# A change to a kernel

A Trainium2 kernel in Tile. Each change is traced through the code before it is run; then its result is given, and at the end why.

## The inputs

From the reference program:

~~~python
kernel_name = 'mk_sandwich_d1_jaxref_r8_0d89ff'
~~~

The reference program's inputs, by name, type and shape:

~~~text
L0_attn_x: float32 [16, 256, 128]
L0_attn_w_qkv: float32 [128, 384]
L0_attn_w_out: float32 [128, 128]
L0_attn_b_out: float32 [128]
L0_ffn_ln1_w: float32 [2, 128]
L0_ffn_ln1_b: float32 [2, 128]
L0_ffn_ln2_w: float32 [2, 128]
L0_ffn_ln2_b: float32 [2, 128]
L0_ffn_wq: float32 [2, 128, 128]
L0_ffn_wk: float32 [2, 128, 128]
L0_ffn_wv: float32 [2, 128, 128]
L0_ffn_wo: float32 [2, 128, 128]
L0_ffn_bq: float32 [2, 128]
L0_ffn_bk: float32 [2, 128]
L0_ffn_bv: float32 [2, 128]
L0_ffn_bo: float32 [2, 128]
L0_ffn_gate_w: float32 [2, 128, 8]
L0_ffn_gate_b: float32 [2, 8]
L0_ffn_e_w1: float32 [2, 8, 128, 512]
L0_ffn_e_b1: float32 [2, 8, 512]
L0_ffn_e_w2: float32 [2, 8, 512, 128]
L0_ffn_e_b2: float32 [2, 8, 128]
~~~

## The kernel

This version passes the check below. Parts that the changes do not touch are left out, as marked.

~~~python
import math
from contextlib import ExitStack
import concourse.bass as bass
import concourse.tile as tile
from concourse import mybir
from concourse.masks import make_identity
from concourse._compat import with_exitstack
F32 = mybir.dt.float32
F32R = mybir.dt.float32r
BF16 = mybir.dt.bfloat16
I32 = mybir.dt.int32
AF = mybir.ActivationFunctionType
ALU = mybir.AluOpType
AX = mybir.AxisListType
PSUM = bass.MemoryType.PSUM
B, T, D = 16, 256, 128
H, HD = 16, 8
L, E, DFF = 2, 8, 512
P = 128
NF = DFF // P
EPS = 1e-5
SCALE = 1.0 / math.sqrt(HD)
NEG = -(2.0 ** 100)
# ... lines 24 to 33 stand in the diff
C_BV = C_BK + 1 + L
NVEC = C_BV + L
R_BOUT, R_BO = 0, D
# ... lines 37 to 46 stand in the diff
def sandwich_kernel(
    ctx: ExitStack,
    tc: tile.TileContext,
    x: bass.AP,
    vecs: bass.AP,
    rows: bass.AP,
    wqk: bass.AP,
    wvo: bass.AP,
    gw: bass.AP,
    w_tok: bass.AP,
    w_seq: bass.AP,
    cuts: bass.AP,
    out: bass.AP,
):
    nc = tc.nc
    const = ctx.enter_context(tc.tile_pool(name="const", bufs=1))
    work = ctx.enter_context(tc.tile_pool(name="work", bufs=2))
    small = ctx.enter_context(tc.tile_pool(name="small", bufs=4))
    ps_s = ctx.enter_context(tc.tile_pool(name="ps_s", bufs=1, space=PSUM))
    ps_a = ctx.enter_context(tc.tile_pool(name="ps_a", bufs=1, space=PSUM))
    ps_m = ctx.enter_context(tc.tile_pool(name="ps_m", bufs=2, space=PSUM))
    dram = ctx.enter_context(tc.tile_pool(name="dram", bufs=1, space=bass.MemoryType.DRAM))
    z = [const.tile([P, 2, D], F32, name=f"z_{b}") for b in range(B)]
    hT2 = [const.tile([P, 2 * T], F32, name=f"hT2_{g}") for g in range(B // 2)]
# ... lines 71 to 81 stand in the diff
        nc.sync.dma_start(t, x[b].rearrange("(i p) d -> p i d", p=P))
        return t
    x0 = {b: load_x(b, "x0", 6) for b in range(2)}
    wqk_sb = const.tile([P, 3, 2, P], F32, name="wqk_sb")
    wvo_sb = const.tile([P, 3, 2, D], F32, name="wvo_sb")
    vec = const.tile([P, NVEC], F32, name="vec")
    row = const.tile([P, NROW], F32, name="row")
    gw_sb = const.tile([P, L, E], F32, name="gw_sb")
    nc.scalar.dma_start(wqk_sb[:, 0], wqk[0])
    cuts_sb = work.tile([4, 2, T], F32, tag="pT", name="cuts_sb", bufs=4)
    nc.scalar.dma_start(cuts_sb, cuts)
    nc.scalar.dma_start(vec, vecs)
    ident = const.tile([P, P], F32, name="ident")
    make_identity(nc, ident)
    nhalf = const.tile([P, 4], F32, name="nhalf")
    nc.gpsimd.memset(nhalf, -0.5)
    masks = [const.tile([P, 4, 64], BF16, name=name) for name in ("mask_q", "mask_k")]
    def make_mask(m):
        full = work.tile([P, 4, P], BF16, tag="an", name=f"full_{m}")
        nc.gpsimd.memset(full, 0.0)
        way = 1 - 2 * m
# ... lines 103 to 138 left out
    before = const.tile([P, P], F32, name="before")
    euler = const.tile([P, 1], F32, name="euler")
    zeros = work.tile([P, 4 * D], F32, tag="w1", name="zeros", bufs=3)
# ... lines 142 to 178 left out
    def stats(mv, src, tag):
        for i in range(mv.shape[1]):
            st = small.tile([P, 6], F32, tag="st", name=f"st_{tag}_{i}")
            nc.vector.bn_stats(st, src[:, i])
            nc.vector.bn_aggr(mv[:, i], st)
    def rsqrt_of(mv, tag):
        n = mv.shape[1]
        rs = small.tile([P, n], F32, tag=f"rs{n}", name=f"rs_{tag}")
        root(rs, mv)
        return rs
    def root(rs, mv):
        nc.gpsimd.tensor_scalar(rs, mv[:, :, 1], EPS, None, ALU.add)
        nc.gpsimd.tensor_tensor(rs, rs, nhalf[:, 0 : mv.shape[1]], ALU.pow)
    def scaled(eng, dst, src, mv, rs):
        for i in range(src.shape[1]):
            eng.tensor_scalar(
                dst[:, i], src[:, i], mv[:, i, 0:1], rs[:, i : i + 1], ALU.subtract, ALU.mult
# ... lines 196 to 203 stand in the diff
    TILES = [(None, 0), (0, 0), (0, 2), (None, 4), (0, 4), (0, 6)]
    def ruled(s, m, nj, o):
        for c in range(2):
            for a in range(NA):
                h = slice(64 * a, 64 * a + 64)
                nc.tensor.matmul(
                    s[:, a, :, o + 64 * c : o + 64 * c + 64], pick[h, c], masks[m][h, 0:nj],
                    start=(c == 0), stop=False, skip_group_check=True,
                )
    def scores_max(n, i, mx, tag):
        u, j0 = TILES[n]
# ... lines 215 to 222 stand in the diff
        for j in range(nj):
            for a in range(NA):
                rows_a = slice(64 * a, 64 * a + ROWMAX)
                qs = q[rows_a, j0 + j, 0:P] if u is None else q[rows_a, j0 + j, P:]
                ks = k[rows_a, j0 + j, 0:P] if u is None else k[rows_a, j0 + j]
# ... lines 228 to 230 left out
        nc.vector.tensor_reduce(
            mx[:, 0 if u is None else 1, :, j0 : j0 + nj], s, AX.X, ALU.max
        )
    def scores_exp(n, i, tag, last):
        u, j0 = TILES[n]
        nj = 4 if u is None else 2
        q, k = qk_rows[i % NQ][:, :, 0], qk_rows[i % NQ][:, :, 1]
        sc = ps_s.tile([P, NA, 512], F32, tag=f"s{1 + n % 2 if last else 2}", name=f"s2_{tag}")
        s = sc.rearrange("p a (j q) -> p a j q", j=nj)
        ruled(s, 1, nj, 0)
        for j in range(nj):
            for a in range(NA):
                rows_a = slice(64 * a, 64 * a + ROWMAX + 2)
# ... lines 244 to 251 left out
    def weighted(n, b, p, av, first):
# ... lines 253 to 256 left out
        for j in range(nj):
            for a in range(NA):
# ... lines 259 to 265 left out
                first.add(c)
    LEAD = 10
    NT = len(TILES)
    EARLY, MAIN, LATE = 0, 1, 2
    class Plan:
        def __init__(self):
            self.steps, self.shift = [], 0
        def put(self, slot, fn, phase=LATE):
            self.steps.append((slot + self.shift, phase, len(self.steps), fn))
        def emit(self):
            with tc.manual_schedule():
                for _, _, _, fn in sorted(self.steps, key=lambda s: s[:3]):
                    fn()
    def plan_norm(plan, s, src, dst, tag, eng=None):
        st = {}
        def first():
            st["mv"] = moments(2, tag)
            stats(st["mv"], src(), tag)
        def second():
# ... lines 285 to 291 stand in the diff
        def normed(k):
            if k == 0:
                st["xn"] = work.tile([P, 4, D], F32, tag="xn", name=f"xn_{i}", bufs=1)
            return st["xn"][:, 2 * k : 2 * k + 2]
        def transpose():
            st["pt"] = transposed([st["xn"][:, k] for k in range(4)], f"i{i}")
        def to_hT():
            st["hT"] = work.tile([P, 2 * T], F32, tag="hT", name=f"hT_{i}")
            hT_of(st["hT"], st["pt"])
        def project(w):
            if w == 1:
                st["hl"] = work.tile([P, 4, 2, T], F32, tag="hl", name=f"hl_{i}", bufs=1)
            if i == 0 and w == 0:
                st["pp", w] = ps_a.tile([P, 2, T], F32, tag="a", name=f"pp_{i}_{w}")
            else:
                st["pp", w] = ps_m.tile([P, 2, T], F32, tag="p", name=f"pp_{i}_{w}", bufs=1)
            nc.tensor.matmul(st["pp", w], wqk_sb[:, a, w], st["hT"], start=True, stop=True)
# ... lines 309 to 311 left out
        def high(w):
            nc.scalar.activation(
                st["hl"][:, 2 * w].bitcast(F32R), st["pp", w], AF.Identity, bias=bias(w)
            )
        def low(w):
            nc.vector.scalar_tensor_tensor(
                st["hl"][:, 2 * w + 1], st["pp", w], bias(w), st["hl"][:, 2 * w],
                ALU.add, ALU.subtract,
            )
        def place(k, n):
            q, kk = n // 2, 2 + n % 2
            nc.sync.dma_start(
                qk_rows[(i + k) % NQ][n : P : 8].bitcast(F32),
                st["hl"][:, q : kk + 1 : kk - q, k],
            )
        def values():
            st["pv"] = ps_m.tile([P, 4, D], F32, tag="m", name=f"pv_{i}")
# ... lines 329 to 333 left out
        def to_va():
            v = va[g % NV]
            for r in range(2):
                nc.scalar.copy(
                    v[:, :, 8 * r : 8 * r + 8, 16 * r : 16 * r + 16 : 2],
                    st["pv"][:, :, 64 * r : 64 * r + 64].rearrange("p i (h d) -> p i h d", d=HD),
# ... lines 340 to 348 stand in the diff
                    plan, s0 - 34, lambda k=k: sources(k), lambda k=k: normed(k), f"i{i}_{k}",
                    nc.vector,
# ... lines 351 to 362 stand in the diff
        for n in range(4):
            plan.put(t + n // 2, lambda n=n: place(0, n), (LATE, EARLY)[n // 2])
            plan.put(t + 2 + n // 2, lambda n=n: place(1, n), (LATE, EARLY)[n // 2])
        plan.put(s0 - 2, values)
        plan.put(s0 - 1, to_va, EARLY)
    def plan_sequence(plan, i, a, b, tag, after):
        s0 = NT * i
        st = {}
        first = set()
        def maximum(n):
            if n == 0:
                st["mx"] = small.tile([P, 2, NA, NJ], F32, tag="mx", name=f"mx_{tag}")
            scores_max(n, i, st["mx"], f"{tag}_{n}")
        def transpose_max():
            st["pm"] = ps_m.tile([P, 512], F32, tag="m", name=f"pm_{tag}")
# ... lines 378 to 395 left out
        def evict():
            st["at"] = work.tile([P, 2, T], F32, tag="at", name=f"at_{tag}")
# ... lines 398 to 403 left out
        def inverse():
# ... lines 405 to 408 left out
        def spread():
# ... lines 410 to 415 left out
        def divide():
            nc.gpsimd.tensor_tensor(st["y"], st["y"], st["r"], ALU.mult)
        def project_out():
            po = ps_m.tile([P, 512], F32, tag="m", name=f"po_{tag}")
            for k in range(2):
                nc.tensor.matmul(
                    po[:, k * D : (k + 1) * D], st["y"][:, k * P : (k + 1) * P], wvo_sb[:, a, 1],
                    start=True, stop=True,
                )
            st["po"] = po[:, 0 : 2 * D].rearrange("p (k d) -> p k d", k=2)
        def products(n):
            if n == 0:
                st["av"] = ps_a.tile([P, 2, T], F32, tag="a", name=f"av_{tag}")
            for k in (n, n + 1):
                weighted(k, b, st["p", k], st["av"], first)
        for n in range(NT):
            plan.put(s0 - LEAD + n, lambda n=n: maximum(n), MAIN)
            plan.put(s0 + n, lambda n=n: exps(n), MAIN)
        for n in range(0, NT, 2):
            plan.put(s0 + n + 3, lambda n=n: products(n))
        plan.put(s0 + NT - LEAD, transpose_max)
        plan.put(s0 + NT - LEAD + 1, high_max, EARLY)
# ... lines 438 to 448 stand in the diff
        st = {}
        def stile(k, name, width=1):
            st[name, k] = small.tile(
                [P, n, width], F32, tag=f"{name}{k}_{n}", name=f"{name}{k}_{tag}", bufs=1
            )
            return st[name, k]
        def largest(k):
            src = st["rest", 0] if k else lg
            mk, tmp = stile(k, "mk"), stile(k, "tmp", E)
            nc.vector.tensor_reduce(mk, src, AX.X, ALU.max)
            nc.vector.tensor_tensor(tmp, src, mk.to_broadcast([P, n, E]), ALU.is_equal)
            nc.vector.tensor_tensor(tmp, tmp, io, ALU.mult)
        def place(k):
            nc.vector.tensor_reduce(pos[:, :, k : k + 1], st["tmp", k], AX.X, ALU.min)
            nc.vector.tensor_tensor(
                oh[k], io, pos[:, :, k : k + 1].to_broadcast([P, n, E]), ALU.is_equal
            )
            if k == 0:
                rest = stile(0, "rest", E)
                nc.vector.scalar_tensor_tensor(rest, oh[0], -BIG, lg, ALU.mult, ALU.add)
# ... lines 469 to 480 left out
    def attention_0(plan):
        def after(plan, s, b, po):
            st = {}
            def bias():
                st["x"] = load_x(b, "xr", 2)
                st["ao"] = work.tile([P, 2, D], F32, tag="ao", name=f"ao_{b}")
                bo = row[:, R_BOUT : R_BOUT + D].unsqueeze(1).to_broadcast([P, 2, D])
                nc.vector.tensor_tensor(st["ao"], po(), bo, ALU.add)
            def an():
                st["an"] = work.tile([P, 2, D], F32, tag="an", name=f"an_{b}")
                return st["an"]
            def residual():
                nc.gpsimd.tensor_tensor(st["an"], st["x"], st["an"], ALU.add)
                nc.sync.dma_start(x1_dram[b], st["an"])
            plan.put(s, bias)
            plan_norm(plan, s + 1, lambda: st["ao"], an, f"a{b}")
            plan.put(s + 3, residual)
            plan_norm(plan, s + 4, lambda: st["an"], lambda: z[b], f"z{b}")
        for g in range(B // 2):
# ... lines 500 to 502 left out
            for b in (2 * g, 2 * g + 1):
                if b + 4 < B:
                    def load(b=b):
                        x0[b + 4] = load_x(b + 4, "x0", 6)
                    plan.put(NT * 2 * g - 26 + 2 * (b % 2), load)
                plan_sequence(plan, b, 0, b, f"0_{b}", after)
    def layer_attention(plan, l, i0, finish):
# ... lines 510 to 520 left out
        first = 18 + 6 * l - plan.shift
# ... lines 522 to 524 left out
        def to_hT(dst, pt):
# ... lines 526 to 529 left out
        def after(plan, s, b, po):
            st = {}
            g, k = divmod(b, 2)
            h = hT2[g][:, k * T : (k + 1) * T]
            def residual():
                nc.vector.tensor_tensor(z[b], z[b], po(), ALU.add)
            def zn():
                st["zn"] = work.tile([P, 2, D], F32, tag="x0", name=f"zn{l}_{b}", bufs=6)
                zns[b] = st["zn"]
                return st["zn"]
            def transpose():
                st["pt"] = transposed([st["zn"][:, k] for k in range(2)], f"c{l}_{b}")
            def affine():
                nc.scalar.activation(
                    h, st["pt"], AF.Identity,
                    bias=vec[:, C_LN2B + l : C_LN2B + l + 1],
                    scale=vec[:, C_LN2W + l : C_LN2W + l + 1], accum_out=hs[:, b : b + 1],
                )
# ... lines 548 to 555 stand in the diff
            def biased(k, g=g):
                zk = z[2 * g + k]
# ... lines 558 to 576 stand in the diff
                zt, st["y"][:, i], w_tok2[:, 2 * b + i // 2, i % 2 : i % 2 + 1], zt,
# ... lines 578 to 585 stand in the diff
            st["pg"] = ps_m.tile([P, 512], F32, tag="m", name=f"pg0_{b}")
            for k in range(2):
                nc.tensor.matmul(
                    st["pg"][:, k * E : (k + 1) * E], h[:, k * P : (k + 1) * P], gw_sb[:, 0],
                    start=True, stop=True,
                )
        def logits():
            gb = row[:, R_GB : R_GB + E].unsqueeze(1).to_broadcast([P, 2, E])
            nc.vector.tensor_tensor(
                lg_tok[:, 2 * b : 2 * b + 2],
                st["pg"][:, 0 : 2 * E].rearrange("p (k e) -> p k e", k=2), gb, ALU.add,
            )
# ... lines 598 to 615 stand in the diff
            return st["pos"]
        steps = top2(lg_tok[:, n], oh, w_tok2[:, n], pos(), f"t{g}")
        def both():
            st["m"] = small.tile([P, 4, E], F32, tag="both", name=f"both_{g}", bufs=2)
            nc.vector.tensor_tensor(st["m"], oh[0], oh[1], ALU.add)
        def rank():
            pr = ps_m.tile([P, 512], F32, tag="m", name=f"pr_{g}")
            st["pr"] = pr[:, 0 : 5 * E].rearrange("p (i e) -> p i e", e=E)
            nc.tensor.matmul(
                st["pr"][:, 0:4], before, st["m"], start=True, stop=False, skip_group_check=True
            )
            for i in range(4):
                nc.tensor.matmul(
                    st["pr"][:, i + 1 :], ones,
                    st["m"][:, i : i + 1].to_broadcast([P, 4 - i, E]),
                    start=False, stop=(i == 3), skip_group_check=True,
# ... lines 632 to 725 stand in the diff
        n = (W_2, NW - W_2)[i]
        t = work.tile([P, n], F32, tag=f"w{i}", name=f"w{i}_{tag}", bufs=3)
        nc.sync.dma_start(t, w[bass.ds(e, 1), :, W_2 * i : W_2 * i + n].squeeze(0))
        if i == 0:
            return t[:, 0:DFF], t[:, DFF:n]
        return t[:, 0 : NF * D].rearrange("p (f d) -> p f d", f=NF), t[:, NF * D : n]
    def plan_expert(plan, s, tag, w, number, h_of, done, ahead=5, last=None):
        st = {}
        def first():
# ... lines 735 to 741 stand in the diff
                        p, w1[:, f * P : (f + 1) * P], h_of(), start=True, stop=True
                    )
                for f, p in fs:
                    nc.scalar.activation(st["gs"][:, f], p, AF.Gelu, bias=b1[:, f : f + 1])
        def second():
            po = ps_a.tile([P, 4, D], F32, tag="a", name=f"pe_{tag}")
            st["po"] = po[:, 0:2] if last is None else [po[:, 0:1]]
            if last is not None:
                po2 = ps_m.tile([P, 4, D], F32, tag="p", name=f"pe2_{tag}", bufs=1)
                st["po"].append(po2[:, 0:1])
            for i in range(2):
                for f in range(NF):
                    nc.tensor.matmul(
                        po[:, i] if last is None else st["po"][i][:, 0],
                        st["gs"][:, f, i * P : (i + 1) * P], st["w2"][0][:, f],
                        start=(f == 0), stop=(f == NF - 1),
                    )
        def fetch_first():
            st["e"] = number()
# ... lines 761 to 767 stand in the diff
            plan.put(s + 2, lambda: last(st["w2"][1]))
# ... lines 769 to 795 stand in the diff
                    st["h"], st["pt"], AF.Identity,
                    bias=vec[:, C_LN2B : C_LN2B + 1], scale=vec[:, C_LN2W : C_LN2W + 1],
                )
# ... lines 799 to 809 stand in the diff
    ix_seq = const.tile([1, B, 2], I32, name="ix_seq")
    def finish_seq(plan, s, b, h):
        st = {}
        def spread():
            st["hb"] = work.tile([P, P], F32, tag="hb", name=f"hb_{b}")
            nc.gpsimd.tensor_scalar(st["hb"], ones, hs[:, b : b + 1], 1.0 / T, ALU.mult, ALU.mult)
        def gate():
            st["pg"] = ps_m.tile([P, 512], F32, tag="m", name=f"pg1_{b}")
            nc.tensor.matmul(st["pg"][:, 0:E], st["hb"], gw_sb[:, 1], start=True, stop=True)
        def logits():
            nc.vector.tensor_tensor(
                lg_seq[:, b], st["pg"][:, 0:E], row[:, R_GB + E : R_GB + 2 * E], ALU.add
            )
        plan.put(s, spread)
        plan.put(s + 6, gate)
        plan.put(s + 7, logits, EARLY)
        if b % 2:
            n = slice(b - 1, b + 1)
            oh = [
                small.tile([P, 2, E], F32, tag=f"oh{k}", name=f"oh{k}_{b}", bufs=1) for k in range(2)
            ]
            steps = top2(lg_seq[:, n], oh, we[:, n], pos_seq[:, n], f"s{b}")
# ... lines 832 to 835 left out
    def plan_seq(plan, s):
        for b in range(B):
            g, i = divmod(b, 2)
            out_st = {}
            def unit(b, k):
                tag = f"s{b}_{k}"
                def number():
# ... lines 843 to 875 left out
                end = u == 2 * B - 1
                plan_expert(
                    plan, s + 2 * u, tag, w_seq, number, lambda: h, halves if end else done,
                    21 if u < 3 else 5, bias if end else None,
# ... lines 880 to 882 left out
            def load(b=b, st=out_st):
                st["x"] = work.tile([P, 2, D], F32, tag="xr", name=f"x1_{b}", bufs=2)
                nc.sync.dma_start(st["x"], x1_dram[b])
            def o_of(b=b, st=out_st):
                st["o"] = work.tile([P, 2, D], F32, tag="an", name=f"o_{b}")
                return st["o"]
            def store(b=b, st=out_st):
                nc.gpsimd.tensor_tensor(st["o"], st["o"], st["x"], ALU.add)
                nc.gpsimd.dma_start(out[b].rearrange("(i p) d -> p i d", p=P), st["o"])
            t = s + 4 * b + 6
            plan.put(t - 4, load)
            if b < B - 1:
                plan_norm(plan, t, lambda b=b: z[b], o_of, f"o{b}")
                plan.put(t + 1, store)
# ... lines 897 to 916 stand in the diff
def kernel(**inputs):
    import numpy as np
    import concourse.bacc as bacc
    from concourse.bass_utils import run_bass_kernel_spmd
    a = {k.removeprefix("L0_"): np.asarray(v) for k, v in inputs.items()}
# ... lines 922 to 924 left out
    wq = np.stack([w_qkv[:, 0:D], *ffn("wq")])
    wk = np.stack([w_qkv[:, D : 2 * D], *ffn("wk")])
    wv = np.stack([w_qkv[:, 2 * D :], *ffn("wv")])
    wo = np.stack([a["attn_w_out"], *ffn("wo")])
    qk_order = np.arange(D).reshape(NA, NJ, HD).transpose(0, 2, 1).ravel()
    v_order = np.arange(D).reshape(NA, 2, 4, HD).transpose(1, 0, 2, 3).ravel()
    o_order = np.arange(D).reshape(NA, 2, 2, 2, HD).transpose(0, 3, 1, 4, 2).ravel()
    zero = np.zeros((1, D), np.float32)
    bq = np.concatenate([zero, ffn("bq")])[:, qk_order]
    bk = np.concatenate([zero, ffn("bk")])[:, qk_order]
    bv = ffn("bv")[:, o_order]
    b1 = ffn("e_b1").reshape(L, E, NF, P)
    vecs = np.concatenate(
        [ffn("ln1_w").T, ffn("ln1_b").T, ffn("ln2_w").T, ffn("ln2_b").T, bq.T, bk.T, bv.T], 1,
    )
# ... lines 940 to 946 stand in the diff
    experts = np.concatenate([ffn("e_w1"), b1.transpose(0, 1, 3, 2), w2, b2], 3)
    half = np.arange(T).reshape(1, T) // 64 - 2 * np.arange(2).reshape(2, 1)
    cuts = np.stack([half == 0, np.where(half == 1, NEG, 0.0)], 1).astype(np.float32)
    maxima = np.broadcast_to(np.array([0.0, -1.0], np.float32)[:, None], (2, 2, T))
    cuts = np.concatenate([cuts, maxima])
    arrays = {
        "x": a["attn_x"],
        "vecs": vecs,
        "rows": rows,
        "wqk": np.stack([wq[:, :, qk_order], wk[:, :, qk_order]], 2),
        "wvo": np.stack([wv[:, :, v_order], wo[:, o_order]], 2),
# ... lines 958 to 963 left out
    ins, args = {}, []
    for name, v in arrays.items():
        v = np.ascontiguousarray(v)
        ins[f"in_{name}"] = v
        args.append(
            nc.dram_tensor(f"in_{name}", v.shape, mybir.dt.from_np(v.dtype), kind="ExternalInput").ap()
        )
    args.append(nc.dram_tensor("out_0", (B, T, D), F32, kind="ExternalOutput").ap())
# ... lines 972 to 975 left out
~~~

## The check

Each version is built for the chip and then run in the instruction-level simulator with its race detector on. The run must end, and the outputs must be finite and agree with the reference within bounds. A version can fail by a data race, a semaphore race, a deadlock, NaN or inf, wrong values, a read of memory that it has not written, or a refusal by the build. The simulator fills memory that was never written with NaN and refuses most reads of bytes that still belong to an earlier tile. Tile gives a tile its slot at its first write; tiles of one tag take their slots in the order in which the code first writes them, while other ready work may be reordered; a deadlock over slots is found when the kernel is built.

## Change 1, to the kernel above

~~~diff
--- before.py
+++ after.py
@@ -24,10 +24,14 @@
 BIG = 3.0e38
 NA, NJ = 2, 8
 ROWMAX, ROWCUT = 62, 60
-TR, NG = 256, 2
-BG = B // NG
-NB = BG * T // TR
-NTILE = 2 * BG * T // TR + E - 1
+TR = 256
+BA = 10
+NB = B * T // TR
+NTILE = 2 * B * T // TR + E - 1
+NA_T = -(-(2 * BA * T - E * (TR - 1)) // TR)
+NB_T = (2 * BA * T + E * (TR - 1)) // TR - NA_T
+TILES_OF = (NA_T, NTILE - NA_T)
+BLOCKS = E * NB + 8
 C_LN1W, C_LN1B, C_LN2W, C_LN2B = 0, L, 2 * L, 3 * L
 C_BQ = 4 * L
 C_BK = C_BQ + 1 + L
@@ -37,10 +41,14 @@
 R_GB = R_BO + L * D
 R_IOTA = R_GB + L * E
 R_BASE = R_IOTA + E
+NS = 2 * E + 1
 R_STEP = R_BASE + E
 R_LESS = R_STEP + NB
-R_TILE = R_LESS + E * E
-NROW = R_TILE + NTILE
+R_SEG = R_LESS + NS * (NS - 1)
+R_BLOCK = R_SEG + NS
+R_EXP = R_BLOCK + NS
+R_TILE = R_EXP + NS
+NROW = R_TILE + max(TILES_OF)
 W_2 = DFF + NF
 NW = W_2 + DFF + D
 @with_exitstack
@@ -71,11 +79,9 @@
     lg_tok = const.tile([P, 2 * B, E], F32, name="lg_tok")
     lg_seq = const.tile([P, B, E], F32, name="lg_seq")
     hs = const.tile([P, B], F32, name="hs")
-    oh_tok = const.tile([P, 2, 2 * B, E], F32, name="oh_tok")
     w_tok2 = const.tile([P, 2 * B, 2], F32, name="w_tok2")
-    at_tok = const.tile([P, 2 * B, 2], F32, name="at_tok")
-    x_rows = [dram.tile([E * NB * TR, D], F32, name=f"x_rows{q}") for q in range(NG)]
-    y_rows = [dram.tile([NTILE * TR, D], F32, name=f"y_rows{q}") for q in range(NG)]
+    ix_tok = const.tile([P, 2 * B, 2], I32, name="ix_tok")
+    tok_rows = dram.tile([BLOCKS * TR, D], F32, name="tok_rows")
     x1_dram = [dram.tile([P, 2, D], F32, name=f"x1_{b}") for b in range(B)]
     def load_x(b, tag, bufs):
         t = work.tile([P, 2, D], F32, tag=tag, name=f"{tag}_{b}", bufs=bufs)
@@ -196,8 +202,8 @@
             )
     def moments(n, tag):
         return small.tile([P, n, 2], F32, tag=f"mv{n}", name=f"mv_{tag}")
-    def transposed(srcs, tag):
-        pt = ps_m.tile([P, 4, P], F32, tag="m", name=f"pt_{tag}")
+    def transposed(srcs, tag, bank="m"):
+        pt = ps_m.tile([P, 4, P], F32, tag=bank, name=f"pt_{tag}", bufs=2 if bank == "m" else 1)
         for i, src in enumerate(srcs):
             nc.tensor.transpose(pt[:, i], src, ident)
         return pt[:, 0 : len(srcs)].rearrange("p i t -> p (i t)")
@@ -215,8 +221,9 @@
         nj = 4 if u is None else 2
         q, k = qk_rows[i % NQ][:, :, 0], qk_rows[i % NQ][:, :, 1]
         slot = NT * i - LEAD + n
+        free = slot < 0 or 2 * B * NT - 4 <= slot < 2 * B * NT
         sc = ps_s.tile(
-            [P, NA, 512], F32, tag=f"s{2 - slot % 2 if slot < 0 else 1}", name=f"s1_{tag}"
+            [P, NA, 512], F32, tag=f"s{2 - slot % 2 if free else 1}", name=f"s1_{tag}"
         )
         s = sc.rearrange("p a (j k) -> p a j k", j=nj)
         ruled(s, 0, nj, 0 if u is None else P)
@@ -285,7 +292,7 @@
             rs = rsqrt_of(st["mv"], tag)
             scaled(eng or nc.gpsimd, dst(), src(), st["mv"], rs)
         plan.put(s, first)
-        plan.put(s + 1, second)
+        plan.put(s + 1, second, MAIN if eng else LATE)
     def plan_pair(plan, i, a, sources, applied, hT_of, done=None):
         s0, g = NT * i, i // 2
         st = {}
@@ -340,9 +347,13 @@
                 )
         for k in range(2):
             if i:
+                t = {
+                    4: k - 26, 2 * B: 2 * k - 22, 2 * B + 2: 4 * k - 26, 2 * B + 4: 4 * k - 29,
+                    2 * B + 6: 4 * k - 32,
+                }.get(i, 6 * k - 34)
                 plan_norm(
-                    plan, s0 - 34 + 6 * k if i != 4 else k - 2, lambda k=k: sources(k),
-                    lambda k=k: normed(k), f"i{i}_{k}",
+                    plan, s0 + t, lambda k=k: sources(k), lambda k=k: normed(k), f"i{i}_{k}",
+                    nc.vector if i in (2 * B, 2 * B + 2) else None,
                 )
             else:
                 plan_norm(
@@ -351,12 +362,14 @@
                 )
             if applied:
                 plan.put(s0 - 19 + 6 * k, lambda k=k: applied(k))
-        plan.put(s0 - 22, transpose)
-        plan.put(s0 - 21, to_hT, EARLY)
-        plan.put(s0 - 20, lambda: project(1))
-        plan.put(s0 - 19, lambda: high(1), EARLY)
-        plan.put(s0 - 19, lambda: low(1))
-        t = s0 - {2: 17}.get(i, 15)
+        t = s0 - {2 * B: 18, 2 * B + 2: 20}.get(i, 22)
+        plan.put(t, transpose)
+        plan.put(t + 1, to_hT, EARLY)
+        t = s0 - {2 * B: 17, 2 * B + 2: 19}.get(i, 20)
+        plan.put(t, lambda: project(1))
+        plan.put(t + 1, lambda: high(1), EARLY)
+        plan.put(t + 1, lambda: low(1))
+        t = s0 - {2: 17, 2 * B: 14}.get(i, 15)
         plan.put(s0 - 19 if i == 0 else t - 1, lambda: project(0), LATE if i else EARLY)
         plan.put(t, lambda: high(0), EARLY)
         plan.put(t, lambda: low(0))
@@ -438,11 +451,12 @@
         plan.put(s0 + NT - LEAD + 1, low_max, EARLY)
         plan.put(s0 + 8, evict, EARLY)
         plan.put(s0 + 8, compact, EARLY)
-        plan.put(s0 + 10, inverse)
-        plan.put(s0 + 13, spread)
-        plan.put(s0 + 16, divide)
-        plan.put(s0 + 18, project_out)
-        after(plan, s0 + 18, b, lambda: st["po"])
+        t = [s0 + k for k in ((9, 11, 14, 15) if i == 2 * B - 1 else (10, 13, 16, 18))]
+        plan.put(t[0], inverse)
+        plan.put(t[1], spread)
+        plan.put(t[2], divide)
+        plan.put(t[3], project_out)
+        after(plan, t[3], b, lambda: st["po"])
     def top2(lg, oh, w, pos, tag):
         n = lg.shape[1]
         io = row[:, R_IOTA : R_IOTA + E].unsqueeze(1).to_broadcast([P, n, E])
@@ -548,8 +562,9 @@
             plan.put(s, residual)
             plan_norm(plan, s + 1, lambda: z[b], zn, f"c{l}_{b}")
             plan.put(s + 4, transpose)
-            plan.put(s + 6, affine, EARLY)
-            finish(plan, s + 6, b, h)
+            t = s + (5 if l == 0 and b == B - 1 else 6)
+            plan.put(t, affine, EARLY)
+            finish(plan, t, b, h)
         for g in range(B // 2):
             def source(k, g=g):
                 return z[2 * g + k]
@@ -558,19 +573,32 @@
                 nc.gpsimd.tensor_tensor(zk, zk, bo.unsqueeze(1).to_broadcast([P, 2, D]), ALU.add)
             if l == 1:
                 for k in range(2):
-                    plan_combine(plan, NT * (i0 + 2 * g) - 44 + 6 * k, 2 * g + k)
+                    t = NT * (i0 + 2 * g)
+                    if g == 0:
+                        plan_combine(plan, t - 26 + 2 * k, k, 2, [t - 23 + 2 * k] * 2)
+                    elif g == 1:
+                        plan_combine(
+                            plan, t - 32 + 4 * k, 2 + k, 1, [t - 27 + 4 * k, t - 26 + 4 * k]
+                        )
+                    else:
+                        t += 4 * k - (36, 40)[g - 2] if g < 4 else 6 * k - 44
+                        plan_combine(plan, t, 2 * g + k, 1, [t + 6, t + 7])
             plan_pair(plan, i0 + 2 * g, 1 + l, source, biased, to_hT)
             for b in (2 * g, 2 * g + 1):
                 plan_sequence(plan, i0 + b, 1 + l, b, f"{1 + l}_{b}", after)
-    def plan_combine(plan, s, b):
+    def plan_combine(plan, s, b, pace, adds):
         st = {}
         def gather(i):
             if i == 0:
                 st["y"] = work.tile([P, 4, D], F32, tag="yg", name=f"yg_{b}")
-            nc.gpsimd.indirect_dma_start(
-                st["y"][:, i], None, y_rows[b // BG],
-                bass.IndirectOffsetOnAxis(ap=ix_y[:, 2 * b + i // 2, i % 2 : i % 2 + 1], axis=0),
-            )
+            get = nc.gpsimd.indirect_dma_start(
+                st["y"][:, i], None, tok_rows,
+                bass.IndirectOffsetOnAxis(ap=ix_tok[:, 2 * b + i // 2, i % 2 : i % 2 + 1], axis=0),
+            ).ins
+            if i == 0 and b in (0, BA):
+                for store in stores[: NA_T + NB_T] if b == 0 else stores[NA_T + NB_T :]:
+                    tc.add_manual_dep(get, store.name, SYNC)
+            apart_from(get)
         def add(i):
             zt = z[b][:, i // 2]
             nc.vector.scalar_tensor_tensor(
@@ -578,8 +606,8 @@
                 ALU.mult, ALU.add,
             )
         for i in range(4):
-            plan.put(s + i, lambda i=i: gather(i))
-            plan.put(s + 6 + i // 2, lambda i=i: add(i))
+            plan.put(s + i // pace, lambda i=i: gather(i))
+            plan.put(adds[i // 2], lambda i=i: add(i))
     def finish_tok(plan, s, b, h):
         st = {}
         def gate():
@@ -598,18 +626,29 @@
         plan.put(s, gate)
         plan.put(s + 1, logits, EARLY)
         if b % 2:
-            plan_rows(plan, s + 4, b // 2)
+            plan_rows(plan, s + (1 if b == B - 1 else 4), b // 2)
     base = row[:, R_BASE : R_BASE + E]
-    taken = [base] * NG
+    taken = [base]
     zns = {}
-    puts = [[] for _ in range(NG)]
+    writes, stores, seen = [], [], [0]
     apart = const.tile([1, 1], F32, name="apart")
-    ix_y = const.tile([P, 2 * B, 2], I32, name="ix_y")
-    ix_tile = [const.tile([1, NTILE, 2], I32, name=f"ix_tile{q}") for q in range(NG)]
+    SYNC = mybir.DependencyInfo(mybir.DependencyClass.Sync, mybir.DependencyReason.DATA)
+    ix_tile = [const.tile([1, n, 2], I32, name=f"ix_tile{q}") for q, n in enumerate(TILES_OF)]
+    run = const.tile([1, 2, E], F32, name="run")
+    scratch = const.tile([1, 160], F32, name="scratch")
+    wide = const.tile([1, max(TILES_OF) * NS], F32, name="wide")
+    def apart_from(ins):
+        tc.declare_no_dep(ins, group="rows", reason="distinct rows")
+        tc.add_to_no_dep_group("rows", ins)
+        nc.gpsimd.memset(apart, 0.0)
     def plan_rows(plan, s, g):
         n = slice(4 * g, 4 * g + 4)
-        oh = [oh_tok[:, k, n] for k in range(2)]
-        q = 2 * g // BG
+        oh = [
+            small.tile([P, 4, E], F32, tag=f"oht{k}", name=f"oht{k}_{g}", bufs=2) for k in range(2)
+        ]
+        q = 0 if 2 * g < BA else 1
+        last = 2 * g + 2 in (BA, B)
+        pace = 2 if 2 * g + 2 in (BA, B - 2, B) else 1
         st = {}
         def pos():
             st["pos"] = small.tile([P, 4, 2], F32, tag="pos4", name=f"pos_{g}")
@@ -632,94 +671,117 @@
                 )
         def address():
             rk = small.tile([P, 4, E], F32, tag="rk", name=f"rk_{g}", bufs=1)
-            old = taken[q]
+            old = taken[-1]
             nc.vector.tensor_tensor(
                 rk, st["pr"][:, 0:4], old.unsqueeze(1).to_broadcast([P, 4, E]), ALU.add
             )
-            taken[q] = small.tile([P, E], F32, tag="taken", name=f"taken_{g}", bufs=2)
-            nc.vector.tensor_tensor(taken[q], st["pr"][:, 4], old, ALU.add)
+            taken.append(small.tile([P, E], F32, tag="taken", name=f"taken_{g}", bufs=2))
+            nc.vector.tensor_tensor(taken[-1], st["pr"][:, 4], old, ALU.add)
             tmp = small.tile([P, 4, E], F32, tag="rk_oh", name=f"rk_oh_{g}", bufs=1)
+            at = small.tile([P, 4, 2], F32, tag="at_tok", name=f"at_tok_{g}", bufs=1)
             for k in range(2):
                 nc.vector.tensor_tensor(tmp, rk, oh[k], ALU.mult)
-                nc.vector.tensor_reduce(at_tok[:, n, k : k + 1], tmp, AX.X, ALU.add)
-            st["ix"] = small.tile([P, 4, 2], I32, tag="ix", name=f"ix_{g}", bufs=2)
-            nc.vector.tensor_copy(st["ix"], at_tok[:, n])
+                nc.vector.tensor_reduce(at[:, :, k : k + 1], tmp, AX.X, ALU.add)
+            nc.vector.tensor_copy(ix_tok[:, n], at)
         def scatter(i, k):
             put = nc.gpsimd.indirect_dma_start(
-                x_rows[q],
-                bass.IndirectOffsetOnAxis(ap=st["ix"][:, i, k : k + 1], axis=0),
+                tok_rows,
+                bass.IndirectOffsetOnAxis(ap=ix_tok[:, 4 * g + i, k : k + 1], axis=0),
                 zns[2 * g + i // 2][:, i % 2], None,
             ).ins
-            tc.declare_no_dep(put, group=f"rows{q}", reason="distinct rows")
-            tc.add_to_no_dep_group(f"rows{q}", put)
-            puts[q].append(put)
-            nc.gpsimd.memset(apart, 0.0)
+            writes.append(put)
+            apart_from(put)
         for i, fn in enumerate(steps):
-            plan.put(s + i, fn)
-        plan.put(s + 5, both)
-        plan.put(s + 6, rank)
-        plan.put(s + 7, address)
+            plan.put(s + i // pace, fn)
+        t = s + 5 // pace
+        plan.put(t, both)
+        plan.put(t + 1, rank)
+        plan.put(t + 2, address)
         for i in range(8):
-            plan.put(s + 9 + i, lambda i=i: scatter(i // 2, i % 2))
-        if 2 * g + 2 == BG * (q + 1):
-            if q + 1 < NG:
-                plan_table(plan, s + 8, q, 2)
-            else:
-                plan_table(plan, s + 8, q, 8)
+            plan.put(t + 5 - pace + i // min(pace, 2), lambda i=i: scatter(i // 2, i % 2))
+        if last:
+            plan_table(plan, t + 3, q, (3, 6)[q])
     def plan_table(plan, s, q, pace):
         st = {}
-        def small_op(shape, name, fn):
-            def step():
-                st[name] = small.tile(shape, F32, tag=name, name=f"{name}{q}", bufs=1)
-                fn(st[name])
-            steps.append(step)
-        def again(fn):
-            steps.append(fn)
         V = nc.vector
-        table = [1, NTILE, E]
-        number = row[0:1, R_TILE : R_TILE + NTILE]
         steps = []
-        small_op([P, E], "count", lambda t: V.tensor_tensor(t, taken[q], base, ALU.subtract))
-        small_op([P, E, NB], "over", lambda t: V.tensor_tensor(
-            t, st["count"].unsqueeze(2).to_broadcast([P, E, NB]),
-            row[:, R_STEP : R_STEP + NB].unsqueeze(1).to_broadcast([P, E, NB]), ALU.is_gt))
-        small_op([P, E], "tiles", lambda t: V.tensor_reduce(t, st["over"], AX.X, ALU.add))
-        small_op([P, E, E], "less", lambda t: V.tensor_tensor(
-            t, st["tiles"].unsqueeze(1).to_broadcast([P, E, E]),
-            row[:, R_LESS : R_LESS + E * E].rearrange("p (e f) -> p e f", f=E), ALU.mult))
-        small_op([P, E], "first", lambda t: V.tensor_reduce(t, st["less"], AX.X, ALU.add))
-        small_op([P, E], "end", lambda t: V.tensor_tensor(t, st["first"], st["tiles"], ALU.add))
-        small_op([P, E], "way", lambda t: V.scalar_tensor_tensor(
-            t, st["first"], float(TR), base, ALU.mult, ALU.subtract))
-        small_op(table, "past", lambda t: V.tensor_tensor(
-            t, st["end"][0:1].unsqueeze(1).to_broadcast(table),
-            number.unsqueeze(2).to_broadcast(table), ALU.is_le))
-        small_op([1, NTILE, 1], "mine", lambda t: V.tensor_reduce(t, st["past"], AX.X, ALU.add))
-        again(lambda: V.tensor_scalar(st["mine"], st["mine"], float(E - 1), None, ALU.min))
-        small_op([1, NTILE, 1], "shown", lambda t: V.tensor_scalar(
-            t, st["mine"], -float(E), None, ALU.add))
-        again(lambda: V.tensor_tensor(
-            st["past"], row[0:1, R_IOTA : R_IOTA + E].unsqueeze(1).to_broadcast(table),
-            st["shown"].to_broadcast(table), ALU.is_equal))
-        again(lambda: V.tensor_tensor(
-            st["past"], st["past"], st["way"][0:1].unsqueeze(1).to_broadcast(table), ALU.mult))
-        small_op([1, NTILE, 1], "block", lambda t: V.tensor_reduce(
-            t, st["past"], AX.X, ALU.add))
-        again(lambda: V.scalar_tensor_tensor(
-            st["block"][:, :, 0], st["block"][:, :, 0], -1.0 / TR, number, ALU.mult, ALU.add))
-        again(lambda: V.tensor_scalar(
-            st["block"], st["block"], float(E * NB - 1), None, ALU.min))
-        again(lambda: V.tensor_copy(ix_tile[q][:, :, 0:1], st["mine"]))
-        again(lambda: V.tensor_copy(ix_tile[q][:, :, 1:2], st["block"]))
-        n = slice(2 * BG * q, 2 * BG * (q + 1))
-        shape = [P, 2 * BG, E]
-        for k in range(2):
-            small_op(shape, "step", lambda t, k=k: V.tensor_tensor(
-                t, oh_tok[:, k, n], st["way"].unsqueeze(1).to_broadcast(shape), ALU.mult))
-            small_op([P, 2 * BG, 1], "to", lambda t: V.tensor_reduce(
-                t, st["step"], AX.X, ALU.add))
-            again(lambda k=k: V.tensor_tensor(
-                ix_y[:, n, k : k + 1], at_tok[:, n, k : k + 1], st["to"], ALU.add))
+        at = [0]
+        def new(name, *shape):
+            n = math.prod(shape)
+            t = scratch[0:1, at[0] : at[0] + n]
+            at[0] += n
+            st[name] = t.rearrange("p (a b) -> p a b", b=shape[1]) if len(shape) > 1 else t
+            return st[name]
+        def broad(n, m):
+            return wide[0:1, 0 : n * m].rearrange("p (a b) -> p a b", b=m)
+        def const_row(o, n):
+            return row[0:1, o : o + n]
+        ns = E if q == 0 else 2 * E
+        nt = TILES_OF[q]
+        count = new("count", E)
+        steps.append(lambda: V.tensor_tensor(count, taken[-1][0:1], base[0:1], ALU.subtract))
+        def blocks(name):
+            t = new(name, E, 1)
+            over = broad(E, NB)
+            steps.append(lambda: V.tensor_tensor(
+                over, count.unsqueeze(2).to_broadcast([1, E, NB]),
+                const_row(R_STEP, NB).unsqueeze(1).to_broadcast([1, E, NB]), ALU.is_gt))
+            steps.append(lambda: V.tensor_reduce(t, over, AX.X, ALU.add))
+            return t[:, :, 0]
+        size, start = new("size", ns), new("start", ns + 1)
+        if q == 0:
+            held = blocks("held")
+            steps.append(lambda: V.tensor_copy(run[:, 1], held))
+            steps.append(lambda: V.tensor_scalar(count, count, 1.0 - TR, None, ALU.add))
+            full = blocks("full")
+            steps.append(lambda: V.tensor_copy(size, full))
+            steps.append(lambda: V.tensor_copy(start, const_row(R_BLOCK, ns + 1)))
+        else:
+            held = blocks("held")
+            steps.append(lambda: V.tensor_tensor(size[:, 0:E], run[:, 1], run[:, 0], ALU.subtract))
+            steps.append(lambda: V.tensor_tensor(size[:, E:], held, run[:, 1], ALU.subtract))
+            steps.append(lambda: V.tensor_copy(start, const_row(R_BLOCK, ns + 1)))
+            steps.append(lambda: V.tensor_tensor(
+                start[:, 0:ns], start[:, 0:ns], run.rearrange("p a e -> p (a e)"), ALU.add))
+        less = broad(ns + 1, ns)
+        first = new("first", ns + 1, 1)
+        of_less = const_row(R_LESS, NS * (NS - 1)).rearrange("p (a b) -> p a b", b=NS - 1)
+        steps.append(lambda: V.tensor_tensor(
+            less, size.unsqueeze(1).to_broadcast([1, ns + 1, ns]), of_less[:, 0 : ns + 1, 0:ns],
+            ALU.mult))
+        steps.append(lambda: V.tensor_reduce(first, less, AX.X, ALU.add))
+        steps.append(lambda: V.tensor_tensor(start, start, first[:, :, 0], ALU.subtract))
+        if q == 0:
+            steps.append(lambda: V.tensor_scalar(
+                run[:, 0], first[:, 0:E, 0], -1.0, float(nt), ALU.mult, ALU.add))
+            steps.append(lambda: V.tensor_scalar(run[:, 0], run[:, 0], 0.0, None, ALU.max))
+            steps.append(lambda: V.tensor_tensor(run[:, 0], run[:, 0], size, ALU.min))
+        past, hot = broad(nt, ns), broad(nt, ns + 1)
+        mine, block = new("mine", nt, 1), new("block", nt, 1)
+        number = const_row(R_TILE, nt)
+        steps.append(lambda: V.tensor_tensor(
+            past, first[:, 1:, 0].unsqueeze(1).to_broadcast([1, nt, ns]),
+            number.unsqueeze(2).to_broadcast([1, nt, ns]), ALU.is_le))
+        steps.append(lambda: V.tensor_reduce(mine, past, AX.X, ALU.add))
+        for o, dst in ((None, block), (R_EXP, None)):
+            def ones_at():
+                V.tensor_tensor(
+                    hot, const_row(R_SEG, ns + 1).unsqueeze(1).to_broadcast([1, nt, ns + 1]),
+                    mine.to_broadcast([1, nt, ns + 1]), ALU.is_equal)
+            def times(o=o):
+                V.tensor_tensor(
+                    hot, hot, (start if o is None else const_row(o, ns + 1)).unsqueeze(1)
+                    .to_broadcast([1, nt, ns + 1]), ALU.mult)
+            steps.append(ones_at)
+            steps.append(times)
+            if o is None:
+                steps.append(lambda: V.tensor_reduce(block, hot, AX.X, ALU.add))
+                steps.append(lambda: V.tensor_tensor(
+                    block[:, :, 0], block[:, :, 0], number, ALU.add))
+                steps.append(lambda: V.tensor_copy(ix_tile[q][:, :, 1:2], block))
+            else:
+                steps.append(lambda: V.tensor_reduce(block, hot, AX.X, ALU.add))
+                steps.append(lambda: V.tensor_copy(ix_tile[q][:, :, 0:1], block))
         for i, fn in enumerate(steps):
             plan.put(s + i // pace, fn)
     def expert(w, e, i, tag):
@@ -735,7 +797,7 @@
             w1, b1 = st["w1"]
             st["gs"] = work.tile([P, NF, T], F32, tag="pT", name=f"gs_{tag}", bufs=4)
             for f2 in range(NF // 2):
-                ph = ps_s.tile([P, 2, 512], F32, tag=f"s{1 + f2}", name=f"ph_{tag}_{f2}")
+                ph = ps_s.tile([P, 2, 512], F32, tag=f"s{2 - f2}", name=f"ph_{tag}_{f2}")
                 fs = [(2 * f2 + i, ph[:, i, 0:T]) for i in range(2)]
                 for f, p in fs:
                     nc.tensor.matmul(
@@ -761,7 +823,7 @@
             st["w1"] = expert(w, st["e"], 0, tag)
         def fetch_second():
             st["w2"] = expert(w, st["e"], 1, tag)
-        plan.put(s - ahead, fetch_first)
+        plan.put(s - ahead, fetch_first, MAIN)
         plan.put(s - ahead + 2, fetch_second)
         plan.put(s + 1, first, MAIN)
         if last is not None:
@@ -769,27 +831,23 @@
         plan.put(s + 3, second)
         plan.put(s + 3, lambda: done(st["po"], st["w2"][1]))
     def plan_tokens(plan, s, q):
-        x_blocks = x_rows[q].rearrange("(c i p) d -> c p i d", i=2, p=P)
-        y_blocks = y_rows[q].rearrange("(c i p) d -> c p i d", i=2, p=P)
+        blocks = tok_rows.rearrange("(c i p) d -> c p i d", i=2, p=P)
         def unit(m):
             tag = f"t{q}_{m}"
             st = {}
             def fetch():
                 e = nc.sync.value_load(ix_tile[q][0:1, m, 0:1], min_val=0, max_val=E - 1)
-                c = nc.sync.value_load(ix_tile[q][0:1, m, 1:2], min_val=0, max_val=E * NB - 1)
+                c = nc.sync.value_load(ix_tile[q][0:1, m, 1:2], min_val=0, max_val=BLOCKS - 1)
                 st["xt"] = work.tile([P, 2, D], F32, tag="xr", name=f"xt_{tag}", bufs=2)
-                load = nc.sync.dma_start(st["xt"], x_blocks[bass.ds(c, 1)].squeeze(0)).ins
-                if m == 0:
-                    for put in puts[q]:
-                        tc.add_manual_dep(
-                            load, put.name,
-                            mybir.DependencyInfo(
-                                mybir.DependencyClass.Sync, mybir.DependencyReason.DATA
-                            ),
-                        )
+                load = nc.sync.dma_start(st["xt"], blocks[bass.ds(c, 1)].squeeze(0)).ins
+                for write in writes[seen[0] :]:
+                    tc.add_manual_dep(load, write.name, SYNC)
+                seen[0] = len(writes)
                 return e
             def turn():
-                st["pt"] = transposed([st["xt"][:, i] for i in range(2)], tag)
+                st["pt"] = transposed(
+                    [st["xt"][:, i] for i in range(2)], tag, "p" if q == 0 or m < NB_T else "m"
+                )
             def affine():
                 st["h"] = work.tile([P, T], F32, tag="r", name=f"ht_{tag}")
                 nc.scalar.activation(
@@ -799,11 +857,17 @@
             def done(po, b2):
                 y = work.tile([P, 2, D], F32, tag="ao", name=f"y_{tag}")
                 nc.vector.tensor_tensor(y, po, b2.unsqueeze(1).to_broadcast([P, 2, D]), ALU.add)
-                nc.gpsimd.dma_start(y_blocks[m], y)
+                c = nc.gpsimd.value_load(
+                    ix_tile[q][0:1, m, 1:2], min_val=0, max_val=BLOCKS - 1
+                )
+                store = nc.gpsimd.dma_start(blocks[bass.ds(c, 1)].squeeze(0), y).ins
+                stores.append(store)
+                writes.append(store)
+                apart_from(store)
             plan_expert(plan, s + 2 * m, tag, w_tok, fetch, lambda: st["h"], done)
             plan.put(s + 2 * m - 1, turn, MAIN)
             plan.put(s + 2 * m, affine, EARLY)
-        for m in range(NTILE):
+        for m in range(TILES_OF[q]):
             unit(m)
     we = const.tile([P, B, 2], F32, name="we")
     pos_seq = const.tile([P, B, 2], F32, name="pos_seq")
@@ -897,20 +961,18 @@
     plan = Plan()
     start_steps(plan)
     attention_0(plan)
-    n = 0
-    for q in range(NG):
-        fill = x_rows[q].rearrange("(c p r) d -> c p r d", p=P, r=8)
-        for c in range(fill.shape[0]):
-            plan.put(4 * n, lambda fill=fill, c=c: nc.sync.dma_start(
-                fill[c].rearrange("p (u r) d -> p u (r d)", u=2),
-                zeros.unsqueeze(1).to_broadcast([P, 2, 4 * D]),
-            ))
-            n += 1
+    fill = tok_rows.rearrange("(c p r) d -> c p r d", p=P, r=8)
+    for c in range(fill.shape[0]):
+        plan.put(4 * c, lambda c=c: nc.sync.dma_start(
+            fill[c].rearrange("p (u r) d -> p u (r d)", u=2),
+            zeros.unsqueeze(1).to_broadcast([P, 2, 4 * D]),
+        ))
     layer_attention(plan, 0, B, finish_tok)
-    S_TOK = 2 * B * NT + 2
-    plan_tokens(plan, S_TOK, 0)
-    plan_tokens(plan, S_TOK + 2 * NTILE, 1)
-    plan.shift = 4 * NTILE + 4
+    S_A = 2 * B * NT + 4
+    S_B = S_A + 2 * NA_T
+    plan_tokens(plan, S_A, 0)
+    plan_tokens(plan, S_B, 1)
+    plan.shift = S_B + 2 * NB_T + 28 - 2 * B * NT
     layer_attention(plan, 1, 2 * B, finish_seq)
     plan_seq(plan, 3 * B * NT + 1)
     plan.emit()
@@ -940,7 +1002,9 @@
     rows = np.concatenate(
         [a["attn_b_out"], ffn("bo").ravel(), ffn("gate_b").ravel(),
          np.arange(E) - E, np.arange(E) * (NB * TR), np.arange(NB) * TR,
-         (np.arange(E)[None] < np.arange(E)[:, None]).ravel(), np.arange(NTILE)]
+         (np.arange(NS - 1)[None] < np.arange(NS)[:, None]).ravel(), np.arange(NS),
+         np.append(np.tile(np.arange(E), 2), E) * NB, np.append(np.tile(np.arange(E), 2), 0),
+         np.arange(max(TILES_OF))]
     ).astype(np.float32)
     w2 = ffn("e_w2").reshape(L, E, NF, P, D).transpose(0, 1, 3, 2, 4).reshape(L, E, P, NF * D)
     b2 = np.broadcast_to(ffn("e_b2")[:, :, None], (L, E, P, D))
~~~

### Trace

1. The hunks, in order.
- Constants: `BA = 10`, `NB = 16`, `NTILE = 32+7 = 39`, `NA_T = ceil(3080/256) = 13`, `NB_T = 7160//256 - 13 = 14`, `TILES_OF = (13, 26)`, `BLOCKS = 136`.
- Row layout: `NS = 17`, new `R_SEG`, `R_BLOCK`, `R_EXP`; `row` grows.
- `x_rows` and `y_rows` merge into one DRAM tile `tok_rows`; `ix_tok` replaces `ix` and `ix_y`.
- `transposed` may use PSUM tag "p" (bufs 1).
- `scores_max`: slots 188..191 alternate tags s2/s1.
- `plan_norm`, `plan_pair`, `plan_sequence`, `affine`: slot and phase moves; `nc.vector` for i = 32, 34.
- `plan_combine`: new slots, gathers from `tok_rows`, manual deps on `stores`.
- `plan_rows`: `oh` in `small`, `taken` running across both rounds, `apart_from`.
- `plan_table` rewritten on `scratch`, `wide`, `run`.
- `plan_expert`: ph tags swapped, `fetch_first` MAIN.
- `plan_tokens`: loads and stores in place at runtime block `c`.
- Fill, slots `S_A = 196`, `S_B = 222`, `shift = 222+28+28-192 = 86`; host `rows`.

2. Do the host row and the scratch tiles fit? After R_STEP (16) the host appends 17×16 = 272, 17, 17, 17 and 26 values, the same as `R_SEG`, `R_BLOCK`, `R_EXP`, `R_TILE`, `NROW`. `scratch` for q = 1: count 8, size 16, start 17, held 8, first 17, mine 26, block 26 = 118 of 160. `wide` holds 26×17 = 442, which is exactly `hot` = `broad(26, 17)`. Each view is written before it is read: `start` by the copy from `R_BLOCK`, `size` in two halves, `run[:, 1]` and `run[:, 0]` in table 0.

3. Are the tables right? `held` counts n in 0..15 with count > 256n, that is ceil(count/256). After `count + 1 - TR`, the test count − 255 > 256n gives floor(count/256). Ten sequences give 5120 entries, so the sum of floors is at least 3080/256 = 12.03, hence 13 full blocks: all 13 tiles of round 0 are full blocks. `run[:, 0] = min(max(13 - first, 0), size)` is the number done per expert. In round 1, segments 0..7 hold `held0 - done` blocks, totalling at most 27 − 13 = 14 = `NB_T`; segments 8..15 hold the rest, with the total at most 39 − 13 = 26. Spare tiles get `mine = 16`, block 128 + (m − first[16]). At least 32 − 13 = 19 tiles are real, so the offset is at most 6, block 134 < 136. For q = 0, `start[8]` comes from `R_BLOCK` entry 8 = 0, but `mine` never reaches 8 as 13 full blocks exist. Each block is processed once, so the in-place store is sound in value.

4. Are tables and scatters emitted before their readers? Sequence b of layer 0 has i = 16 + b, s0 = 6i. For b = 9: s0 = 150, after at 168, finish 174, `plan_rows` 178, pace 2, t = 180, address 182, table 0 from 183. It has 27 steps at pace 3, ending at 191 LATE. The first fetch is at `S_A - 5 = 191`, phase MAIN, which sorts before LATE. The count therefore matters. Steps for q = 0: count 1; held 2 (3); run copy (4); count shift (5); full 2 (7); size, start (9); less, first, start (12); three run steps (15); past, mine (17); first loop pass 5 (22); second pass 4 (26). The count is 26, not 27. Index 25 falls at 183 + 25//3 = 183 + 8 = 191. Indices 24 and 25 both land in slot 191, phase LATE.

5. What those two steps are. Index 24 is `V.tensor_reduce(block, hot, ...)` and index 25 is `V.tensor_copy(ix_tile[q][:, :, 0:1], block)`, the expert numbers. The slot needs rechecking, since one slot decides it. `plan_sequence`: i = 25 ≠ 31, so `t[3] = s0 + 18 = 168`. `after`: `t = s + 6 = 174`. `finish_tok`: b = 9 is odd and not B − 1, so `s + 4 = 178`. `plan_rows` with g = 4: `2g + 2 = 10 = BA`, pace 2, `t = 178 + 5 // 2 = 180`, `plan_table(plan, t + 3, q, 3)` = 183. Shift is 0 during layer 0, because `plan.shift` is set only after both `plan_tokens` calls. The call is `layer_attention(plan, 0, B, finish_tok)`, so i0 = 16 and s0 = 6 × 25 = 150 holds.

6. The reader. `plan_tokens(plan, 196, 0)`, unit 0 calls `plan_expert(plan, s + 2 * m, ...)` with the default `ahead=5`, and the change sets `plan.put(s - ahead, fetch_first, MAIN)`: slot 191, phase 1. `emit` sorts by `s[:3]` = (slot, phase, order), so (191, 1) comes before (191, 2). `fetch_first` runs `number()` = `fetch`, whose first line is `nc.sync.value_load(ix_tile[q][0:1, m, 0:1], min_val=0, max_val=E - 1)`. It is traced before index 25. Does anything else write column 0 of `ix_tile[0]`? The tile is new from `const.tile`, and the printed lines show only two writers: index 21 (slot 183 + 7 = 190) for column 1 and index 25 for column 0. Tile draws dependencies from traced order, so the load precedes the write, and the copy waits for the load rather than the other way round. The tile already has its slot from the write at 190, so the build sees a written tile; bytes 0..3 of it are unwritten when the register load reads them. The expert index of tile 0 is thus taken from memory never written, on every schedule. Unit 1 fetches at 193 and is clear.

7. Round 1, briefly. b = 15: s0 = 186, t[3] = 201, finish 206, rows 207, t = 209, table from 212. It has 1+2+4+3+2+9 = 21 steps at pace 6, ending at 215. First fetch is at 222 − 5 = 217, after it. Scatters of g = 7 run from 212 to 215, before 217, so every round-1 load has them in `writes`. `run` is finished at 183 + 4 = 187.

8. DRAM ordering, briefly. Loads depend by `add_manual_dep` on new entries of `writes` only; later loads lean on the first load's wait having passed on the same issuing sequencer. Round-0 loads overlap scatters of g = 5..7, which land only in non-full or later blocks. Gathers: b = 0 starts at 192 + 86 − 26 = 252; stores index 26 is tile m = 13 of round 1, done at 222 + 26 + 3 = 251, so `stores[:27]` is complete. For b = 10: 252 + 86 − 44 = 294, after the last store at 275. Whether the race detector accepts no-dep accesses at runtime offsets, the Trainium skill does not say.

9. PSUM tags, briefly. Tag "p" is 2 KiB for `[P, 4, P]` fp32, one bank as for `pp`. The last layer-0 projection is at 180 − 16 = 164; token turns use "p" from 195 up to 222 + 26 − 1 = 247, each freed by `affine` one slot later; layer 1's `project(1)` is at 278 − 17 = 261. No overlap holds the slot. The swapped ph tags against `scores_max` at 268 onward are each consumed within their step or by the next reduce.

10. Weighing. The certain fault is step 6: the `value_load` of `ix_tile[0][0, 0, 0]` at (191, MAIN) is traced ahead of its only writer at (191, LATE). The remaining doubt is the length of the hidden `top2` steps, which does not enter `t`, and how the simulator reports it: as an unwritten read, or as an out-of-range expert index into `w_tok`; both fall under the same class. Possible DRAM races rank below. The forecast is failure by a read of unwritten memory.

Verdict before the run: it reads memory that it has not written, or goes out of bounds (chance of passing: 10 in 100).

### Result

The version read memory that it had not written, or went out of bounds.

~~~text
RuntimeError: Attempt to read data for sbuf tensor ix_tile0_158 (id: 59) accessed memory that's uninitialized
~~~

## Trying a fix

Step 6 found it. The message's `ix_tile0_158` is `ix_tile[0]`, whose column 0 is read in slot 191 MAIN and written in 191 LATE. Every table step must precede slot 191. Pace 4 puts index 25 at 183 + 6 = 189, leaving the token slots and `fetch_first` untouched.

~~~diff
--- before.py
+++ after.py
@@ -701,5 +701,5 @@
             plan.put(t + 5 - pace + i // min(pace, 2), lambda i=i: scatter(i // 2, i % 2))
         if last:
-            plan_table(plan, t + 3, q, (3, 6)[q])
+            plan_table(plan, t + 3, q, (4, 6)[q])
     def plan_table(plan, s, q, pace):
         st = {}
~~~

All 26 steps of table 0 are traced by slot 189, so both columns are written before the loads at 191; `address` at 182 still precedes the table. Round 1 already ends at 215, before 217. Step order and tile sizes stay the same, so no new space or slot fault is expected. The remaining doubt is a race at the runtime offsets of `tok_rows`, or wrong values that the first stop hid. Chance of passing: 82 in 100.

The patched version passed the check.

The run confirms the diagnosis and the move to slot 189. The patch cures the fault: the load now finds its table written. It gives up only the spacing of three table steps per slot in round 0. "Every table step must precede slot 191" is too strong, since a final copy in 191 EARLY would also come before the MAIN load. The patched version was not run on a chip.

## Why change 1 failed

The deciding rule comes from the code: `emit` sorts by slot, then phase, then the order in which the steps were put, and a reader traced before the only writer of its bytes has no earlier write to wait on.

In the original kernel a margin of slots protected the load: table 0 wrote `ix_tile` in slot 182 and the fetch came in 189.

By the code a chip would be harmed too (not run): tile 0 would take its expert number from stale SBUF and use it to index `w_tok`.

The trace in hindsight. The forecast was right, and step 6 decided it on the slot arithmetic of steps 4 and 5. Step 4 first said "It has 27 steps"; the count is 26, as the same step then corrected.

The message settles the doubt of step 10: the simulator reports an unwritten read, not an out-of-range index.

The DRAM ordering of step 8 was a doubt, not a named fault. The failing run stopped before it could be tested; the patched version then passed with the race detector on.

To carry over. When a change to a slot-and-phase plan moves a producer later or a consumer earlier, by slot or by phase, or alters the number or the pace of the producer's steps, count the steps to the last write of the bytes that are read. Compare its slot, phase and, where both are equal, its order with those of the first reader.
